# A change to a kernel

A Trainium2 kernel in raw Bass. Each change is traced through the code before it is run; then its result is given, and at the end why.

## The inputs

From the reference program:

~~~python
kernel_name = 'mk_early_fusion_d1_tok_img1024_r4_8daf4b'
~~~

The reference program's inputs, by name, type and shape:

~~~text
x: float32 [32, 3, 96, 96]
txt: float32 [32, 32, 256]
L0_tok_ln1_g: float32 [768]
L0_tok_ln1_b: float32 [768]
L0_tok_W_proj: float32 [768, 256]
L0_tok_b_proj: float32 [256]
L0_tok_ln2_g: float32 [256]
L0_tok_ln2_b: float32 [256]
L0_tok_cls_token: float32 [1, 1, 256]
L0_tok_pos_emb: float32 [1, 37, 256]
L0_attn_q_w: float32 [16, 64, 256]
L0_attn_q_b: float32 [16, 1, 64]
L0_attn_k_w: float32 [16, 64, 256]
L0_attn_k_b: float32 [16, 1, 64]
L0_attn_v_w: float32 [16, 64, 256]
L0_attn_v_b: float32 [16, 1, 64]
L0_attn_l_w: float32 [256, 1024]
L0_attn_l_b: float32 [1, 256]
L0_ffn_w_g: float32 [256, 8]
L0_ffn_c_fc: float32 [8, 256, 1024]
L0_ffn_c_proj: float32 [8, 1024, 256]
~~~

## The kernel

This version passes the check below. Parts that the changes do not touch are left out, as marked.

~~~python
from contextlib import ExitStack
import concourse.bass as bass
from concourse import mybir
F32 = mybir.dt.float32
F32R = mybir.dt.float32r
BF16 = mybir.dt.bfloat16
I32 = mybir.dt.int32
U32 = mybir.dt.uint32
ALU = mybir.AluOpType
ACT = mybir.ActivationFunctionType
AX = mybir.AxisListType.X
BATCH, SEQ, D = 32, 69, 256
NPATCH, NTXT, PD = 36, 32, 768
HEADS, HD = 16, 64
NEXP, FF, TOPK = 8, 1024, 2
TOKENS = BATCH * SEQ
CAP = TOPK * 5 * TOKENS // (4 * NEXP)
CAP += CAP % 2
# ... lines 19 to 22 left out
KF = FF // 128
PAIRS = HEADS // 2
PT = BATCH * NPATCH // 128
PIECE = 3 * HEADS * HD // 6
A_LN = 3
PBUF = 5
WARM = 4
NOW = 3
BPG = 4
GROUPS = BATCH // BPG
GT = BPG * SEQ
TPG = 3
TR = GT // TPG
TILES = GROUPS * TPG
NQKV = 3 * PAIRS
UNITS = 2 * BPG
BANKS = 4
EARLY = 4
LEAD = 2
RING = 4
EACH = 2 * BPG
# ... lines 44 to 51 stand in the diff
SPOTS = NEXP * PARTS * XT
PICKS = 11
PLACED = 4
SPREAD = 4
FOUND = 4
FAR = 1 << 15
def runs(first, count):
    found = []
    for b in range(BPG):
        n = 0
        while n < count:
            t, r = divmod(b * SEQ + first + n, TR)
            m = min(count - n, TR - r)
            found.append((b, n, r, t, m))
            n += m
    return found
def patch_runs(p):
    found = []
    for n in range(p * 128, (p + 1) * 128):
        b, r = divmod(n, NPATCH)
        t, row = divmod(b * SEQ + 1 + r, TR)
# ... lines 73 to 98 left out
def wait(eng, sem, step, f):
    assert step.k is None or f(step.i) >= 0
    if step.k is not None or f(step.i) > 0:
        eng.wait_ge(sem, step.of(f))
def wait_apart(eng, sem, step, f):
    wait(eng, sem, step, f)
    if step.k is not None:
        eng.nop(nofuse=True)
def bank_uses():
# ... lines 108 to 113 left out
    return {use: (n % BANKS, n // BANKS + 1) for n, use in enumerate(order)}
# ... lines 115 to 137 left out
def program(nc, patches, txt, ln1_g, ln1_b, w_proj, b_proj, ln2_g, ln2_b, cls, pos,
# ... lines 139 to 142 left out
    with ctx:
        def sb(name, shape, dt=F32, stack=ctx):
            return stack.enter_context(nc.sbuf_tensor(name, shape, dt))
        def sem(name):
            return ctx.enter_context(nc.semaphore(name))
# ... lines 148 to 155 left out
        xg = [held[0:XR, i * XT * ROW:(i + 1) * XT * ROW].rearrange("p (t n) -> p t n", n=ROW) for i in range(2)]
# ... lines 157 to 160 left out
        ones = sb("ones", [TR, XR], BF16)
# ... lines 162 to 167 left out
        spot = sb("spot", [TR, XR])
        place_of = sb("place_of", [XR, NEXP, XT])
# ... lines 170 to 180 left out
        part = sb("part", [TR, TOPK, TPG, NEXP])
# ... lines 182 to 184 left out
        carry = sb("carry", [XR, CHOICES])
# ... lines 186 to 189 left out
        in_row = sb("in_row", [TR, TPG * TOPK, XR], BF16)
        in_tile = sb("in_tile", [TR, TPG * TOPK, XT])
        tile_id = sb("tile_id", [TR, TPG * TOPK, PARTS, XT])
        in_spot = sb("in_spot", [TR, TPG * TOPK, NEXP, PARTS * XT], BF16)
        table = sb("table", [XR, TOPK * NEXP, PARTS, XT])
        token = sb("token", [XR, TOPK * NEXP, XT])
        second = sb("second", [XR, NEXP, XT])
        found = sb("found", [XR, NEXP, XT])
        found_ix = [sb(f"found_ix{i}", [XR, XT], I32) for i in range(2)]
        bmem = ctx.enter_context(ExitStack())
        wq_hi = sb("wq_hi", [128, KD, NQKV * 128], F32R, bmem)
        wq_lo = sb("wq_lo", [128, KD, NQKV * 128], F32R, bmem)
        wl_hi = sb("wl_hi", [128, PAIRS, D], F32R, bmem)
        wl_lo = sb("wl_lo", [128, PAIRS, D], F32R, bmem)
        qkv = [sb(f"qkv{i}", [128, 3, GT], F32, bmem) for i in range(RING)]
        with ExitStack() as rmem:
            raw0 = sb("raw0", [128, PAIRS * D + KP * D + 3 * PD], F32, rmem)
# ... lines 207 to 213 stand in the diff
        bq_sb = sb("bq_sb", [128, NQKV], F32, bmem)
        bl_sb = sb("bl_sb", [128, KD], F32, bmem)
        wg_sb = sb("wg_sb", [128, KD, NEXP], F32, bmem)
        wg_mid = sb("wg_mid", [128, KD, NEXP], F32, bmem)
        part_of = sb("part_of", [128, 128], F32, bmem)
        z_stat = sb("z_stat", [128, 6], F32, bmem)
        z_mv = [sb(f"z_mv{i}", [128, 2], F32, bmem) for i in range(2)]
        z_rs = [sb(f"z_rs{i}", [128, 1], F32, bmem) for i in range(2)]
        z_row = [sb(f"z_row{i}", [128, D], F32, bmem) for i in range(4)]
        g2_sb = sb("g2_sb", [128, D], F32, bmem)
        b2_sb = sb("b2_sb", [128, D], F32, bmem)
        bp_sb = sb("bp_sb", [2, D], F32, bmem)
        with ExitStack() as amem:
            pT_hi0 = sb("pT_hi0", [128, KP, 128], F32R, amem)
            pT_lo0 = sb("pT_lo0", [128, KP, 128], F32R, amem)
            a_stat = sb("a_stat", [128, 2, 6], F32, amem)
            a_mv = [sb(f"a_mv{i}", [128, 2], F32, amem) for i in range(4)]
            a_var = [sb(f"a_var{i}", [128, 1], F32, amem) for i in range(4)]
            stat_row = [sb(f"stat_row{i}", [2, 128], F32, amem) for i in range(2)]
            gain_bias = sb("gain_bias", [128, KP, 2], F32, amem)
            sums = sb("sums", [2, D], F32, amem)
            g1_sb = sb("g1_sb", [128, KP], F32, amem)
            b1_sb = sb("b1_sb", [128, KP], F32, amem)
            pT_hi = [pT_hi0, sb("pT_hi1", [128, KP, 128], F32R, amem)]
            pT_lo = [pT_lo0, sb("pT_lo1", [128, KP, 128], F32R, amem)]
            spin = sb("spin", [128, D], BF16, amem)
        flat0 = raw0[:, :]
        wq_raw = raw1[:, :].rearrange("p (k n) -> p k n", k=KD)
        wl_raw = flat0[:, 0:PAIRS * D].rearrange("p (k n) -> p k n", k=PAIRS)
        at = PAIRS * D
        wp_raw = flat0[:, at:at + KP * D].rearrange("p (k n) -> p k n", k=KP)
        at += KP * D
        patch = [flat0[:, at + i * PD:at + (i + 1) * PD] for i in range(3)] + [qkv[2 + i][:, :, :].rearrange("p c n -> p (c n)")[:, 0:PD] for i in range(2)]
        at += 2 * PD
        wp_hi = ctx0[0][:, :, :].rearrange("p c n -> p (c n)")[:, 0:KP * D].rearrange("p (k n) -> p k n", k=KP)
        wp_lo = ctx0[1][:, :, :].rearrange("p c n -> p (c n)")[:, 0:KP * D].rearrange("p (k n) -> p k n", k=KP)
# ... lines 250 to 261 stand in the diff
            xn = sb("xn", [TR, TPG, D], F32, smem)
            n_stat = sb("n_stat", [TR, TPG, 6], F32, smem)
            n_mv = sb("n_mv", [TR, TPG, 2], F32, smem)
            n_rs = sb("n_rs", [TR, TPG], F32, smem)
        bmem.close()
        with ExitStack() as cmem:
            raw_fc = sb("raw_fc", [128, KD, FF], F32, cmem)
            raw_pj = sb("raw_pj", [128, KF, D], F32, cmem)
            fc_hi = sb("fc_hi", [128, KD, FF], F32R, cmem)
            fc_lo = sb("fc_lo", [128, KD, FF], F32R, cmem)
            pj_hi = sb("pj_hi", [128, KF, D], F32R, cmem)
            pj_lo = sb("pj_lo", [128, KF, D], F32R, cmem)
            xe_hi = sb("xe_hi", [128, KD, CAP], F32R, cmem)
            xe_lo = sb("xe_lo", [128, KD, CAP], F32R, cmem)
# ... lines 276 to 282 stand in the diff
        s_wql = [sem(f"s_wql{i}") for i in range(6)]
        s_patch = [sem(f"s_patch{i}") for i in range(PBUF)]
        s_rows = [sem(f"s_rows{i}") for i in range(4)]
        s_spin, s_zeros, s_half, s_masks, s_n_rs, s_m_rs = (
            sem(n) for n in ("s_spin", "s_zeros", "s_half", "s_masks", "s_n_rs", "s_m_rs"))
        s_a_ln, s_a_std, s_z_rs, s_turned, s_stat, s_pT, s_pT_hi, s_pT_lo, s_z, s_z1, s_z_ln, s_zmul, s_zrow = (
            sem(n) for n in ("s_a_ln", "s_a_std", "s_z_rs", "s_turned", "s_stat", "s_pT", "s_pT_hi", "s_pT_lo", "s_z", "s_z1", "s_z_ln",
                             "s_zmul", "s_zrow"))
        s_wp_hi, s_wp_lo, s_wq_hi, s_wq_lo, s_wq_lo2, s_wl_hi, s_wl_lo, s_gb, s_cs, s_sums = (
            sem(n) for n in ("s_wp_hi", "s_wp_lo", "s_wq_hi", "s_wq_lo", "s_wq_lo2", "s_wl_hi", "s_wl_lo", "s_gb", "s_cs", "s_sums"))
        s_full = [sem(f"s_full{i}") for i in range(BANKS)]
        s_free = [sem(f"s_free{i}") for i in range(BANKS)]
        s_h, s_n_ln, s_xn, s_xT_hi, s_xT_lo = (sem(n) for n in ("s_h", "s_n_ln", "s_xn", "s_xT_hi", "s_xT_lo"))
        s_vt, s_score, s_top, s_sub, s_exp, s_zs, s_zi, s_val, s_ctx, s_c_hi, s_c_lo = (
            sem(n) for n in ("s_vt", "s_score", "s_top", "s_sub", "s_exp", "s_zs", "s_zi", "s_val", "s_ctx", "s_c_hi", "s_c_lo"))
        s_begun = sem("s_begun")
        s_h2, s_h2_out, s_m_ln, s_x2 = (sem(n) for n in ("s_h2", "s_h2_out", "s_m_ln", "s_x2"))
        s_pick, s_place, s_found, s_found_ix, s_chosen, s_rank, s_gap, s_egap, s_prob, s_ids, s_sent = (
            sem(n) for n in ("s_pick", "s_place", "s_found", "s_found_ix", "s_chosen", "s_rank", "s_gap", "s_egap",
                             "s_prob", "s_ids", "s_sent"))
        s_reach, s_in_row, s_spread, s_blank, s_parts = (
            sem(n) for n in ("s_reach", "s_in_row", "s_spread", "s_blank", "s_parts"))
        s_half_mid, s_half_gelu, s_half_hi, s_half_lo = (sem(n) for n in ("s_half_mid", "s_half_gelu", "s_half_hi", "s_half_lo"))
        s_part_of, s_wg_mid, s_last, s_denom, s_share = (sem(n) for n in ("s_part_of", "s_wg_mid", "s_last", "s_denom", "s_share"))
# ... lines 307 to 314 stand in the diff
            return bank, lambda i: USE[(kind, i + shift, c)][1]
        def f32(ap):
            return ap.bitcast(F32)
        every = rows[:, :, :].rearrange("p (g t) d -> p t g d", t=TPG)
        block = ctx.enter_context(nc.Block())
        @block.sync
        def _(sp):
            def load_patch(i):
                sp.dma_start(patch[i], patches[i]).then_inc(s_patch[i], 16)
            def load_wq(n):
                w = slice(n * PIECE, (n + 1) * PIECE)
                sp.dma_start(wq_raw[:, :, w], w_qkv.rearrange("(k p) n -> p k n", p=128)[:, :, w]).then_inc(s_wql[n], 16)
            def move_rows(i):
                sp.wait_ge(s_zrow, i + 1)
                for n, m, t, r in PATCH_RUNS[i]:
                    sp.dma_start(rows[r:r + m, t, :], z_row[i % 4][n:n + m, :]).then_inc(s_rows[i % 4], 16)
            sp.dma_start(ident[:, :], ident_in).then_inc(s_ident, 16)
            load_patch(0)
# ... lines 333 to 336 left out
            sp.wait_ge(s_zeros, 1)
# ... lines 338 to 346 left out
            for b in range(BPG):
                t, r = divmod(b * SEQ, TR)
# ... lines 349 to 404 left out
            sp.wait_ge(s_added, 16 * XT * NEXP)
        @block.gpsimd
        def _(pool):
# ... lines 408 to 412 left out
            pool.memset(pos_sb[:, :, :], 0.0).then_inc(s_zeros, 1)
# ... lines 414 to 419 left out
            pool.iota(carry[:, :], pattern=[[CAP - 1, TOPK], [0, NEXP]], base=0, channel_multiplier=0,
# ... lines 421 to 425 left out
            pool.iota(place_of[:, :, :], pattern=[[0, NEXP], [XR, XT]], base=0, channel_multiplier=1,
                      allow_small_or_imprecise_dtypes=True).then_inc(s_masks, 1)
            pool.iota(begins[:, :], pattern=[[XR, XT + 1]], base=0, channel_multiplier=0,
                      allow_small_or_imprecise_dtypes=True).then_inc(s_masks, 1)
            pool.iota(spot[:, :], pattern=[[1, XR]], base=-XR, channel_multiplier=0,
# ... lines 431 to 434 left out
            pool.memset(begins[:, XT:XT + 1], float(CAP)).then_inc(s_masks, 1)
# ... lines 436 to 439 left out
            def add_positions(st, shift):
                g = st.of(lambda i: i + shift)
                r = rows[:, g * TPG:(g + 1) * TPG, 0:D] if st.k is None else rows[:, bass.ds(g * TPG, TPG), 0:D]
                pool.tensor_tensor(r, r, pos_sb[:, :, :], ALU.add).then_inc(s_h, 1)
# ... lines 444 to 449 left out
            def shift_rows(i):
                z = z_row[i % 4][:, :]
                pool.wait_ge(s_zmul, i + 1)
                pool.tensor_tensor(z, z, b2_sb[:, :], ALU.add).then_inc(s_zrow, 1)
# ... lines 454 to 492 left out
            def root_mid(st, shift):
                if st.i + shift >= 1:
                    wait_apart(pool, s_sent, st, lambda i: 16 * (i + shift))
                root(m_rs[:, :], st, s_m_ln, lambda i: 3 * (i + shift + 1), s_m_rs)
# ... lines 497 to 499 left out
            def weigh(st, shift):
# ... lines 501 to 509 left out
                pool.tensor_tensor(prob[:, 1, :], prob[:, 0, :], e_gap[:, :], ALU.mult).then_inc(s_prob, 1)
                before(3)
                for k in range(TOPK):
                    pool.tensor_tensor(part[:, k, :, :], chosen[:, :, k, :],
                                       prob[:, k, :].unsqueeze(2).broadcast_to([TR, TPG, NEXP]), ALU.mult).then_inc(s_prob, 1)
                before(5)
                pool.tensor_tensor(sent[:, :, D + 1:], part[:, 0, :, :], part[:, 1, :, :], ALU.add).then_inc(s_prob, 1)
# ... lines 517 to 522 left out
            def spread(st, shift):
# ... lines 524 to 531 left out
                for n in range(PARTS):
                    pool.tensor_tensor(tile_id[:, :, n, :].rearrange("p (t k) s -> p t k s", k=TOPK),
                                       in_tile[:, :, :].rearrange("p (t k) s -> p t k s", k=TOPK),
                                       parts_of[:, t, n:n + 1].unsqueeze(3).broadcast_to([TR, TPG, TOPK, XT]), ALU.mult)\
# ... lines 536 to 540 left out
                pool.tensor_tensor(in_spot[:, :, :, :],
# ... lines 542 to 544 left out
                                   .broadcast_to([TR, TPG * TOPK, NEXP, PARTS * XT]), ALU.mult).then_inc(s_spread, 1)
            def weigh_last():
# ... lines 547 to 551 left out
                pool.tensor_tensor(gap[:, :], gap[:, :], m_rs[:, :], ALU.mult).then_inc(s_gap, 1)
# ... lines 553 to 555 left out
                pool.tensor_tensor(prob[:, 1, :], prob[:, 0, :], e_gap[:, :], ALU.mult).then_inc(s_share, 1)
                pool.wait_ge(s_share, 2)
                for k in range(TOPK):
                    pool.tensor_tensor(part[:, k, :, :], chosen[:, :, k, :],
                                       prob[:, k, :].unsqueeze(2).broadcast_to([TR, TPG, NEXP]), ALU.mult).then_inc(s_prob, 1)
                before(2)
                pool.tensor_tensor(sent[:, :, D + 1:], part[:, 0, :, :], part[:, 1, :, :], ALU.add).then_inc(s_prob, 1)
# ... lines 563 to 583 left out
            for i in range(2):
                pool.memset(xg[i][:, :, :], 0.0).then_inc(s_zeros, 1)
            pool.wait_ge(s_zeros, 3)
            pool.memset(xg[0][:, :, D:D + 1].bitcast(I32), FAR).then_inc(s_blank, 1)
            root_mid(Step(GROUPS), -1)
            weigh_last()
            spread(Step(GROUPS), -1)
            def fetch(st, shift):
                p = (st.i + shift) % 2
                if st.k is not None or st.i + shift > 0:
                    pool.memset(xg[p][:, :, D:D + 1].bitcast(I32), FAR).then_inc(s_blank, 1)
                wait(pool, s_blank, st, lambda i: i + shift + 1)
                wait_apart(pool, s_found_ix, st, lambda i: i + shift + 1)
                for t, n in enumerate(SIZES):
                    pool.indirect_dma_start(xg[p][0:n, t, :], None, x2_dram,
                                            bass.IndirectOffsetOnAxis(ap=found_ix[p][0:n, t:t + 1].bitcast(U32), axis=0),
                                            bounds_check=TOKENS - 1, oob_is_err=False).then_inc(s_xg[p][t * 2 // XT], 16)
                    if t == 0 and st.k is None and st.i + shift == 0:
                        pool.sem_inc(s_begun, 1)
            pool.wait_ge(s_sent, 16 * (GROUPS - 1))
            pool.wait_ge(s_last, 32)
            fetch(Step(0), 0)
            def stage_d(st):
                p = st.i % 2
                wait_apart(pool, s_added, st, lambda i: 16 * XT * i)
                if st.i == 0:
                    pool.wait_ge(s_h2_out, 16 * GROUPS)
                if st.i + 1 < NEXP:
                    fetch(st, 1)
                for t, n in enumerate(SIZES):
                    wait_apart(pool, s_yrow, st, lambda i: XT * i + t + 1)
                    pool.indirect_dma_start(out, bass.IndirectOffsetOnAxis(ap=xg[p][0:n, t, D:D + 1].bitcast(U32), axis=0),
                                            yrow[p][0:n, t, :], None, bounds_check=TOKENS - 1, oob_is_err=False,
                                            compute_op=ALU.add).then_inc(s_added, 16)
            sweep(pool, stage_d, NEXP, 1, 1, 2)
        @block.scalar
        def _(act):
            def high_patches(i):
                act.wait_ge(s_pT, i + 1)
                if i >= 2:
                    act.wait_ge(s_z, i - 1)
                for h in range(2):
                    act.activation(pT_hi[i % 2][:, 3 * h:3 * h + 3, :],
                                   pair[i % 2][:, h, 0:384].rearrange("p (k n) -> p k n", k=3), ACT.Copy).then_inc(s_pT_hi, 1)
            def put_stats(i):
# ... lines 629 to 631 left out
                act.activation(stat_row[i % 2][:, :], vt_ps[0:2, 0:128], ACT.Copy).then_inc(s_stat, 1)
            def scale_rows(i):
# ... lines 634 to 636 left out
                act.activation(z, z, ACT.Copy, scale=z_rs[i % 2][:, 0:1]).then_inc(s_zmul, 1)
# ... lines 638 to 641 left out
            def high_wq(n):
                w = slice(n * PIECE, (n + 1) * PIECE)
                act.wait_ge(s_wql[n], 16)
                act.activation(wq_hi[:, :, w], wq_raw[:, :, w], ACT.Copy).then_inc(s_wq_hi, 1)
# ... lines 646 to 651 left out
            def put_xT(st, shift, blocks=range(KD)):
                for c in blocks:
                    bank, nth = use("xt", st, shift, c)
                    wait(act, s_full[bank], st, nth)
                    act.activation(xT_hi[(st.i + shift) % 2][:, c, :], shared[bank][:, 0:GT], ACT.Copy).then_inc(s_xT_hi, 1)
# ... lines 657 to 661 left out
            def put_ctx(st, u):
                wait(act, s_ctx, st, lambda i: UNITS * i + u + 1)
                act.activation(ctx_hi[st.i % 2][:, u, :], ct_ps[:, 0:GT], ACT.Copy).then_inc(s_c_hi, 1)
# ... lines 665 to 673 left out
            def put_x2T(st, shift):
                for c in range(KD):
                    bank, nth = use("x2t", st, shift, c)
                    wait(act, s_full[bank], st, nth)
                    act.activation(x2T[:, c, :], shared[bank][:, 0:GT], ACT.Copy).then_inc(s_free[bank], 1)
# ... lines 679 to 681 left out
            for k in range(KP):
                act.activation(wp_hi[:, k, :], wp_raw[:, k, :], ACT.Copy, scale=g1_sb[:, k:k + 1]).then_inc(s_wp_hi, 1)
            for i in range(PT):
# ... lines 685 to 703 left out
                if i >= PT - 2:
                    act.wait_ge(s_wll, 16)
                    w = slice((i - PT + 2) * 4, (i - PT + 3) * 4)
                    act.activation(wl_hi[:, w, :], wl_raw[:, w, :], ACT.Copy).then_inc(s_wl_hi, 1)
# ... lines 708 to 714 left out
            def take_rows():
                act.wait_ge(s_m_ln, 3 * (GROUPS - 1) + 1)
                for n, (a, b) in enumerate(((0, 1), (1, TPG))):
                    bank, nth = USE[("ytr", GROUPS - 1, n)]
                    copied = act.activation(h2[:, a:b, :], shared[bank][0:TR, 0:(b - a) * D].rearrange("p (t d) -> p t d", d=D),
                                            ACT.Copy).then_inc(s_free[bank], 1)
# ... lines 721 to 750 left out
            def split_fc(st, shift, q):
                wait(act, s_fcl, st, lambda i: 16 * (i + shift + 1))
                wait(act, s_mid, st, lambda i: KF * (i + shift))
                w = slice(q * FF // 4, (q + 1) * FF // 4)
                act.activation(fc_hi[:, :, w], raw_fc[:, :, w], ACT.Copy).then_inc(s_fc_hi, 1)
            def split_pj(st, q):
                wait(act, s_pjl, st, lambda i: 16 * (i + 1))
                wait(act, s_y, st, lambda i: XT * i)
                w = slice(q * KF // 4, (q + 1) * KF // 4)
                act.activation(pj_hi[:, w, :], raw_pj[:, w, :], ACT.Copy).then_inc(s_pj_hi, 1)
            def put_xe(st, shift):
                for n in range(2 * KD):
                    c, h = n // 2, n % 2
                    wait(act, s_xe, st, lambda i: 2 * KD * (i + shift) + n + 1)
                    bank = (vt_ps, ct_ps)[h]
                    a, b = HALVES[h]
                    act.activation(xe_hi[:, c, a:b], bank[:, 0:b - a], ACT.Copy).then_inc(s_xe_hi, 1)
            for q in range(4):
                split_fc(Step(0), 0, q)
            def put_first(h):
                a, b = HALVES[h]
                for c in range(KD):
                    act.wait_ge(s_xe, KD * h + c + 1)
                    act.activation(xe_hi[:, c, a:b], (vt_ps, ct_ps)[c][:, 0:b - a], ACT.Copy).then_inc(s_xe_hi, 1)
# ... lines 775 to 777 left out
                if f >= 2:
                    act.wait_ge(s_half_lo, f - 1)
                act.activation(act_f[f % 2][:, a:b], pair[f % 2][:, 0, 0:b - a], ACT.Gelu).then_inc(s_half_gelu, 1)
            put_first(0)
            for f in range(EARLY):
                first_gelu(f)
            put_first(1)
            for f in range(EARLY, KF):
                first_gelu(f)
            def stage_d(st):
                first = st.i == 0 and st.k is None
                for f in range(KF):
                    wait(act, s_mid, st, lambda i: KF * i + f + 1)
                    wait(act, s_act_lo, st, lambda i: KF * i + f - 1)
                    if first and f < 2:
                        act.wait_ge(s_half_lo, KF - 1 + f)
                    for h, (a, b) in list(enumerate(HALVES))[first:]:
                        gelu = act.activation(act_f[f % 2][:, a:b], pair[f % 2][:, h, 0:b - a], ACT.Gelu)
# ... lines 796 to 805 stand in the diff
            def norm_patches(i):
                dve.wait_ge(s_patch[i % PBUF], 16 * (i // PBUF + 1))
                x = patch[i % PBUF]
                for h in range(2):
                    stats = dve.bn_stats(a_stat[:, h, :], x[:, h * 384:(h + 1) * 384])
                stats.then_inc(s_a_ln, 1)
                if i >= 4:
                    dve.wait_ge(s_turned, i - 3)
                dve.wait_ge(s_a_ln, A_LN * i + 1)
                dve.bn_aggr(a_mv[i % 4][:, :], a_stat[:, :, :].rearrange("p a b -> p (a b)")).then_inc(s_a_ln, 1)
                dve.wait_ge(s_a_ln, A_LN * i + 2)
                dve.tensor_scalar(a_var[i % 4][:, :], a_mv[i % 4][:, 1:2], EPS, None, ALU.add).then_inc(s_a_ln, 1)
            def low_patches(i):
                for h in range(2):
                    dve.wait_ge(s_pT_hi, 2 * i + h + 1)
                    dve.tensor_tensor(pT_lo[i % 2][:, 3 * h:3 * h + 3, :],
                                      pair[i % 2][:, h, 0:384].rearrange("p (k n) -> p k n", k=3),
                                      f32(pT_hi[i % 2][:, 3 * h:3 * h + 3, :]), ALU.subtract).then_inc(s_pT_lo, 1)
            def norm_z(i):
# ... lines 825 to 834 left out
                dve.scalar_tensor_tensor(z_rs[p][:, :], a_var[i % 4][:, :], EPS, z_mv[p][:, 1:2], ALU.mult, ALU.add).then_inc(s_z_ln, 1)
# ... lines 836 to 838 left out
                dve.scalar_tensor_tensor(z, raw, z_mv[p][:, 0:1], g2_sb[:, :], ALU.subtract, ALU.mult).then_inc(s_z1, 1)
# ... lines 840 to 844 left out
            def norm_in(st, shift):
                src = rows_of(st, shift)
                wait(dve, s_h, st, lambda i: i + shift + 1)
                for t in range(TPG):
                    stats = dve.bn_stats(n_stat[:, t, :], src[t])
# ... lines 850 to 855 left out
                dve.tensor_scalar(n_rs[:, :], n_mv[:, :, 1], EPS, None, ALU.add).then_inc(s_n_ln, 1)
# ... lines 857 to 860 left out
            def norm_in_end(st, shift):
                src = rows_of(st, shift)
                wait(dve, s_n_rs, st, lambda i: i + shift + 1)
                for t in range(TPG):
                    done = dve.tensor_scalar(xn[:, t, :], src[t], n_mv[:, t, 0:1], n_rs[:, t:t + 1],
                                             ALU.subtract, ALU.mult)
# ... lines 867 to 876 left out
            def take_max(st, u):
                sc = pair[0][0:SEQ, :, 0:GT].rearrange("s e (q k) -> s e q k", k=SEQ)
                tp = top[:, :].rearrange("s (e q) -> s e q", e=2)
# ... lines 880 to 884 left out
                dve.tensor_tensor(ex, sc, tp.unsqueeze(3).broadcast_to([SEQ, 2, BPG, SEQ]), ALU.subtract)\
                    .then_inc(s_sub, 1)
            def sum_exp(st, u):
                wait(dve, s_exp, st, lambda i: UNITS * i + u + 1)
                dve.tensor_reduce(zsum[:, :], expo[u % 2][:, :, :], AX, ALU.add).then_inc(s_zs, 1)
                wait(dve, s_zs, st, lambda i: UNITS * i + u + 1)
                dve.reciprocal(zinv[:, :], zsum[:, :]).then_inc(s_zi, 1)
            def weigh_values(st, u):
# ... lines 893 to 895 left out
                zi = zinv[:, :].rearrange("s (e q) -> s q e", e=2).unsqueeze(3).broadcast_to([SEQ, BPG, 2, HD])
                dve.tensor_tensor(vals[u % 2][:, :, :].rearrange("s (q e) d -> s q e d", e=2),
                                  vt_ps[0:SEQ, :].rearrange("s (q e d) -> s q e d", e=2, d=HD), zi, ALU.mult)\
# ... lines 899 to 908 left out
            def norm_last():
                last = GROUPS - 1
                for n, tiles in enumerate((range(1), range(1, TPG))):
                    bank, nth = USE[("ytr", last, n)]
                    dve.wait_ge(s_full[bank], nth)
                    for t in tiles:
                        at = (t - tiles[0]) * D
                        stats = dve.bn_stats(m_stat[:, t, :], shared[bank][0:TR, at:at + D])
                stats.then_inc(s_m_ln, 1)
                dve.wait_ge(s_m_ln, 3 * last + 1)
                for t in range(TPG):
                    stats = dve.bn_aggr(m_mv[:, t, :], m_stat[:, t, :])
                stats.then_inc(s_m_ln, 1)
                dve.wait_ge(s_m_ln, 3 * last + 2)
                dve.tensor_scalar(m_rs[:, :], m_mv[:, :, 1], EPS, None, ALU.add).then_inc(s_m_ln, 1)
# ... lines 924 to 926 left out
            def residual(st, shift):
                g = st.of(lambda i: i + shift)
                parts = ((0, 1), (1, TPG))
                for n, (a, b) in enumerate(parts):
                    bank, nth = use("ytr", st, shift, n)
                    wait(dve, s_full[bank], st, nth)
                    src = rows[:, g * TPG + a:g * TPG + b, 0:D] if st.k is None else rows[:, bass.ds(g * TPG + a, b - a), 0:D]
                    dve.tensor_tensor(h2[:, a:b, :], shared[bank][0:TR, 0:(b - a) * D].rearrange("p (t d) -> p t d", d=D),
                                      src, ALU.add).then_inc(s_free[bank], 1)
            def norm_mid(st, shift):
# ... lines 937 to 940 left out
                for t in range(TPG):
                    stats = dve.bn_stats(m_stat[:, t, :], h2[:, t, :])
                stats.then_inc(s_m_ln, 1)
                wait_apart(dve, s_m_ln, st, lambda i: 3 * (i + shift) + 1)
                for t in range(TPG):
                    stats = dve.bn_aggr(m_mv[:, t, :], m_stat[:, t, :])
                stats.then_inc(s_m_ln, 1)
                wait(dve, s_m_ln, st, lambda i: 3 * (i + shift) + 2)
                dve.tensor_scalar(m_rs[:, :], m_mv[:, :, 1], EPS, None, ALU.add).then_inc(s_m_ln, 1)
            def norm_mid_end(st, shift):
                wait(dve, s_m_rs, st, lambda i: i + shift + 1)
                wait(dve, s_h2, st, lambda i: i + shift + 1)
                for t in range(TPG):
                    done = dve.tensor_scalar(sent[:, t, 0:D], h2[:, t, :], m_mv[:, t, 0:1], m_rs[:, t:t + 1],
                                             ALU.subtract, ALU.mult)
# ... lines 956 to 963 left out
            def pick(st, shift, k):
                at = 6 * k
                src = (logits, rest)[k][:, :, :]
# ... lines 967 to 978 left out
                dve.tensor_reduce(best[:, k, :], src, AX, ALU.max).then_inc(s_pick, 1)
                before(at + 1)
                dve.tensor_tensor(is_top[:, :, :], src, wide(best[:, k, :]), ALU.is_equal).then_inc(s_pick, 1)
                before(at + 2)
                dve.scalar_tensor_tensor(cand[:, :, :], is_top[:, :, :], -float(NEXP), expert[:, :, :], ALU.mult, ALU.add)\
# ... lines 984 to 987 left out
                dve.scalar_tensor_tensor(chosen[:, :, k, :], expert[:, :, :], -float(NEXP), wide(first[:, k, :]),
                                         ALU.add, ALU.is_equal).then_inc(s_pick, 1)
                before(at + 5)
                if k == 0:
                    dve.scalar_tensor_tensor(rest[:, :, :], chosen[:, :, 0, :], -3.0e38, logits[:, :, :], ALU.mult, ALU.add)\
                        .then_inc(s_pick, 1)
                else:
                    dve.tensor_tensor(chosen_b[:, :, :], chosen[:, :, :, :].rearrange("p t k e -> p t (k e)"),
                                      sign[:, :, :].rearrange("p k e -> p (k e)").unsqueeze(1)
                                      .broadcast_to([TR, TPG, CHOICES]), ALU.mult).then_inc(s_chosen, 1)
            def take_counts(st, shift):
                bank, nth = use("rank", st, shift, 0)
                wait(dve, s_full[bank], st, nth)
                dve.tensor_tensor(rank[:, :, :], shared[bank][0:TR, 0:TPG * CHOICES].rearrange("p (t c) -> p t c", c=CHOICES),
                                  carry[0:TR, :].unsqueeze(1).broadcast_to([TR, TPG, CHOICES]), ALU.add).then_inc(s_rank, 1)
                wait(dve, s_rank, st, lambda i: i + shift + 1)
                dve.tensor_tensor(carry[:, :], carry[:, :], shared[bank][0:XR, TPG * CHOICES:(TPG + 1) * CHOICES], ALU.add)\
                    .then_inc(s_free[bank], 1)
            def put_place(st, shift):
# ... lines 1007 to 1010 left out
                dve.tensor_tensor(rank[:, :, :], rank[:, :, :], chosen[:, :, :, :].rearrange("p t k e -> p t (k e)"), ALU.mult)\
                    .then_inc(s_place, 1)
                before(1)
                dve.tensor_reduce(place[:, :], rank[:, :, :].rearrange("p t (k e) -> p (t k) e", e=NEXP), AX, ALU.add)\
# ... lines 1015 to 1019 left out
            def put_row(st, shift):
# ... lines 1021 to 1024 left out
                dve.tensor_reduce(tile_no[:, :], reached[:, :, 0:XT], AX, ALU.add).then_inc(s_place, 1)
                before(3)
                dve.scalar_tensor_tensor(row_no[:, :], tile_no[:, :], -float(XR), place[:, :], ALU.mult, ALU.add)\
                    .then_inc(s_place, 1)
                before(4)
                dve.tensor_tensor(in_row[:, :, :], row_no[:, :].unsqueeze(2).broadcast_to([TR, TPG * TOPK, XR]),
                                  spot[:, :].unsqueeze(1).broadcast_to([TR, TPG * TOPK, XR]), ALU.is_equal).then_inc(s_in_row, 1)
                wait(dve, s_free[bank], st, nth)
            def add_table(st, shift):
# ... lines 1034 to 1036 left out
                dve.tensor_tensor(flat, flat, shared[bank][0:XR, 0:TOPK * SPOTS], ALU.add).then_inc(s_free[bank], 1)
# ... lines 1038 to 1044 left out
            dve.tensor_scalar(gain_bias[:, :, 0], g1_sb[:, :], -1.0, None, ALU.mult).then_inc(s_gb, 1)
            dve.tensor_copy(gain_bias[:, :, 1], b1_sb[:, :]).then_inc(s_gb, 1)
            for k in range(KP):
                dve.wait_ge(s_wp_hi, k + 1)
                dve.scalar_tensor_tensor(wp_lo[:, k, :], wp_raw[:, k, :], g1_sb[:, k:k + 1], f32(wp_hi[:, k, :]),
                                         ALU.mult, ALU.subtract).then_inc(s_wp_lo, 1)
# ... lines 1051 to 1053 left out
            dve.tensor_tensor(sums[:, :], lone[1][0:2, 0:D], bp_sb[:, :], ALU.add).then_inc(s_sums, 1)
# ... lines 1055 to 1129 left out
            wide = [XR, NEXP, XT]
# ... lines 1131 to 1135 left out
            dve.scalar_tensor_tensor(token[:, :, :], table[:, :, 0, :], 128.0, table[:, :, 1, :], ALU.mult, ALU.add)\
                .then_inc(s_found, 1)
            dve.wait_ge(s_found, 2)
            dve.tensor_tensor(second[:, :, :], second[:, :, :], token[:, NEXP:, :], ALU.mult).then_inc(s_found, 1)
            dve.wait_ge(s_found, 3)
            dve.scalar_tensor_tensor(found[:, :, :], token[:, 0:NEXP, :], float(FAR), second[:, :, :], ALU.add, ALU.add)\
                .then_inc(s_found, 1)
            dve.wait_ge(s_found, FOUND)
            def index(st, shift):
                e = st.of(lambda i: i + shift)
                src = found[:, e, :] if st.k is None else found[:, bass.ds(e, 1), :].rearrange("p o t -> p (o t)")
                dve.tensor_copy(found_ix[(st.i + shift) % 2][:, :], src).then_inc(s_found_ix, 1)
# ... lines 1148 to 1152 left out
            def low_pj(st, q):
                wait(dve, s_pj_hi, st, lambda i: 4 * i + q + 1)
                w = slice(q * KF // 4, (q + 1) * KF // 4)
                dve.tensor_tensor(pj_lo[:, w, :], raw_pj[:, w, :], f32(pj_hi[:, w, :]), ALU.subtract).then_inc(s_pj_lo, 1)
            def low_xe(st, shift, c):
                for h in range(2):
                    n = 2 * c + h
                    a, b = HALVES[h]
                    wait(dve, s_xe_hi, st, lambda i: 2 * KD * (i + shift) + n + 1)
                    dve.tensor_tensor(xe_lo[:, c, a:b], (vt_ps, ct_ps)[h][:, 0:b - a], f32(xe_hi[:, c, a:b]), ALU.subtract)\
                        .then_inc(s_xe_lo, 1)
# ... lines 1164 to 1166 left out
            def low_first(h):
                a, b = HALVES[h]
                for c in range(KD):
                    dve.wait_ge(s_xe_hi, KD * h + c + 1)
                    dve.tensor_tensor(xe_lo[:, c, a:b], (vt_ps, ct_ps)[c][:, 0:b - a], f32(xe_hi[:, c, a:b]), ALU.subtract)\
                        .then_inc(s_xe_lo, 1)
            def first_act(f):
                a, b = HALVES[0]
                dve.wait_ge(s_half_gelu, f + 1)
                dve.tensor_copy(act_hi[:, f, a:b], act_f[f % 2][:, a:b]).then_inc(s_half_hi, 1)
                dve.wait_ge(s_half_hi, f + 1)
                dve.tensor_tensor(act_lo[:, f, a:b], act_f[f % 2][:, a:b], f32(act_hi[:, f, a:b]), ALU.subtract)\
                    .then_inc(s_half_lo, 1)
            low_first(0)
            dve.wait_ge(s_h2_out, 16 * GROUPS)
            for f in range(EARLY):
                first_act(f)
            low_first(1)
            for f in range(EARLY, KF):
                first_act(f)
            def stage_d(st):
                p = st.i % 2
                col = D + 1 + st.of(lambda i: i)
                if st.i + 1 < NEXP:
                    index(st, 1)
                def put_y(t):
# ... lines 1193 to 1199 stand in the diff
                    if f == 0:
                        wait(dve, s_y, st, lambda i: XT * i)
                    dve.tensor_copy(act_hi[:, f, w], act_f[f % 2][:, w]).then_inc(s_act_hi, 1)
                    wait(dve, s_act_hi, st, lambda i: KF * i + f + 1)
                    dve.tensor_tensor(act_lo[:, f, w], act_f[f % 2][:, w], f32(act_hi[:, f, w]), ALU.subtract)\
                        .then_inc(s_act_lo, 1)
                    if f < 4:
                        low_pj(st, f)
                more = st.i + 1 < NEXP
                for t in range(XT // 2):
                    if more:
                        low_fc(st, 1, t)
                    put_y(t)
                if more:
                    low_fc(st, 1, 3)
                    low_xe(st, 1, 0)
                put_y(3)
# ... lines 1217 to 1220 left out
                wait(dve, s_added, st, lambda i: 16 * XT * i)
# ... lines 1222 to 1225 left out
        def _(pe):
            def three(dst, terms, first=True, last=True):
                for n, (l_hi, l_lo, r_hi, r_lo) in enumerate(terms):
# ... lines 1229 to 1308 left out
            def turn_values(m):
# ... lines 1310 to 1312 left out
                for b in range(BPG):
                    done = pe.transpose(vt_ps[0:SEQ, b * 128:(b + 1) * 128], qkv[m % RING][:, 2, b * SEQ:(b + 1) * SEQ],
                                        ident[:, :])
                done.then_inc(s_vt, 1)
            def score(m):
# ... lines 1318 to 1320 left out
                for b in range(BPG):
                    s = slice(b * SEQ, (b + 1) * SEQ)
                    for e in range(2):
                        r = slice(HD * e, HD * (e + 1))
                        done = pe.matmul(pair[0][0:SEQ, e, s], qkv[m % RING][r, 1, s], qkv[m % RING][r, 0, s],
                                         start=True, stop=True)
                done.then_inc(s_score, 1)
            def context(st, u):
# ... lines 1329 to 1331 left out
                for b in range(BPG):
                    for e in range(2):
                        done = pe.matmul(ct_ps[HD * e:HD * (e + 1), b * SEQ:(b + 1) * SEQ], vals[u % 2][:, 2 * b + e, :],
# ... lines 1335 to 1370 left out
            def turn_y(st, shift):
                taken(st, "proj", shift, range(KD))
                for n, tiles in enumerate((range(1), range(1, TPG))):
# ... lines 1374 to 1395 left out
            def count(st, shift):
# ... lines 1397 to 1402 left out
                for b in range(TPG):
                    done = pe.matmul(shared[bank][0:XR, TPG * CHOICES:(TPG + 1) * CHOICES], ones[:, :],
                                     chosen_b[:, b, :], start=(b == 0), stop=(b == TPG - 1))
                done.then_inc(s_full[bank], 1)
            def tabulate(st, shift):
# ... lines 1408 to 1410 left out
                for k in range(TOPK):
                    for t in range(TPG):
                        c = t * TOPK + k
                        done = pe.matmul(shared[bank][0:XR, k * SPOTS:(k + 1) * SPOTS], in_row[:, c, :],
# ... lines 1415 to 1493 left out
            def turn_slots(st, shift, c):
                p = (st.i + shift) % 2
                for h in range(2):
                    n = 2 * c + h
                    wait(pe, s_xg[p][h], st, lambda i: 16 * XT // 2 * ((i + shift) // 2 + 1))
                    wait(pe, s_xe_lo, st, lambda i: 2 * KD * (i + shift) + n - 1)
                    for t in range(XT // 2):
                        m = SIZES[3 * h + t]
                        done = pe.transpose((vt_ps, ct_ps)[h][:, t * XR:t * XR + m],
                                            xg[p][0:m, 3 * h + t, c * 128:(c + 1) * 128], ident[0:m, 0:m])
                    done.then_inc(s_xe, 1)
            def turn_first(h):
                pe.wait_ge(s_xg[0][h], 16 * XT // 2)
                for c in range(KD):
                    if h:
                        pe.wait_ge(s_xe_lo, c + 1)
                    for t in range(XT // 2):
                        m = SIZES[3 * h + t]
                        done = pe.transpose((vt_ps, ct_ps)[c][:, t * XR:t * XR + m],
                                            xg[0][0:m, 3 * h + t, c * 128:(c + 1) * 128], ident[0:m, 0:m])
                    done.then_inc(s_xe, 1)
            def multiply(st, t, blocks):
                r = slice(t * XR, t * XR + SIZES[t])
# ... lines 1517 to 1522 stand in the diff
                return three(pair[f % 2][:, h, 0:b - a],
                             [(fc_hi[:, k, w], fc_lo[:, k, w], xe_hi[:, k, a:b], xe_lo[:, k, a:b]) for k in range(KD)])
            def expand_first(f):
                if f >= 2:
                    pe.wait_ge(s_half_gelu, f - 1)
                expand(f, 0).then_inc(s_half_mid, 1)
            turn_first(0)
            pe.wait_ge(s_fc_hi, 4)
            for _ in range(8):
                pe.matmul(pair[0][:, 0, 0:D], fc_hi[:, 0, 0:128], fc_hi[:, 0, 0:D], start=True, stop=True)
            pe.wait_ge(s_xe_lo, KD)
            pe.wait_ge(s_fc_lo, 4)
            for f in range(EARLY):
                expand_first(f)
            turn_first(1)
            for f in range(EARLY, KF):
                expand_first(f)
            def stage_d(st):
                first = st.i == 0 and st.k is None
                wait(pe, s_xe_lo, st, lambda i: 2 * KD * (i + 1))
                wait(pe, s_fc_lo, st, lambda i: 4 * (i + 1))
                for f in range(KF):
                    wait(pe, s_gelu, st, lambda i: KF * i + f - 1)
                    if f == 0:
                        wait(pe, s_yrow, st, lambda i: XT * i - 2)
                    for h in range(first, 2):
                        done = expand(f, h)
                    done.then_inc(s_mid, 1)
                wait(pe, s_pj_lo, st, lambda i: 4 * (i + 1))
                if first:
                    pe.wait_ge(s_half_lo, KF)
                for t in range(2):
                    wait(pe, s_yrow, st, lambda i: XT * i + t - 1)
                together = 1 if st.i == NEXP - 1 and st.k is None else 2
                for f in range(KF):
                    wait(pe, s_act_lo, st, lambda i: KF * i + f + 1)
                    for t in range(together):
                        done = multiply(st, t, range(f, f + 1))
                        if f == KF - 1:
                            done.then_inc(s_y, 1)
                for t in range(together, 2):
                    multiply(st, t, range(KF)).then_inc(s_y, 1)
                for t in range(2, XT):
                    if t in (3, 4) and st.i + 1 < NEXP:
# ... lines 1567 to 1573 stand in the diff
           L0_attn_v_w, L0_attn_v_b, L0_attn_l_w, L0_attn_l_b, L0_ffn_w_g, L0_ffn_c_fc, L0_ffn_c_proj):
    import numpy as np
    import concourse.bacc as bacc
    from concourse.bass_utils import run_bass_kernel_spmd
    def blocks(w):
        return np.asarray(w).reshape(PAIRS, 128, -1)
    TOKEN_NO = np.arange(TOKENS).reshape(TILES, TR).T
    side = 96 // 16
    p = np.asarray(x).reshape(BATCH, 3, side, 16, side, 16).transpose(0, 2, 4, 3, 5, 1)
    p = p.reshape(PT, 128, PD)
    q, k, v = blocks(L0_attn_q_w), blocks(L0_attn_k_w), blocks(L0_attn_v_w)
    w_qkv = np.stack([q, k, v], 1).reshape(NQKV, 128, D).transpose(2, 0, 1).reshape(D, NQKV * 128)
    q, k, v = blocks(L0_attn_q_b), blocks(L0_attn_k_b), blocks(L0_attn_v_b)
    b_qkv = np.stack([q, k, v], 1).reshape(NQKV, 128).T
    inputs = dict(
        patches=p, txt=txt, ln1_g=np.asarray(L0_tok_ln1_g).reshape(KP, 128).T,
        ln1_b=np.asarray(L0_tok_ln1_b).reshape(KP, 128).T, w_proj=L0_tok_W_proj,
        b_proj=np.asarray(L0_tok_b_proj).reshape(1, D), ln2_g=np.asarray(L0_tok_ln2_g).reshape(1, D),
# ... lines 1592 to 1604 left out
    return r.results[0]["out"].reshape(BATCH, SEQ, D)
~~~

## The check

Each version is built for the chip and then run in the instruction-level simulator with its race detector on. The run must end, and the outputs must be finite and agree with the reference within bounds. A version can fail by a data race, a semaphore race, a deadlock, NaN or inf, wrong values, a read of memory that it has not written, or a refusal by the build. The simulator fills memory that was never written with NaN and refuses most reads of bytes that still belong to an earlier tile.

## Change 1, to the kernel above

~~~diff
--- before.py
+++ after.py
@@ -44,8 +44,9 @@
 ALL = UNITS * GROUPS
 ROW = D + 1 + NEXP
 XT = 6
-XR = -(-CAP // (2 * XT)) * 2
+XR = 128
 SIZES = [min(XR, CAP - t * XR) for t in range(XT)]
+SHORT = SIZES[-1]
 HALVES = ((0, XT // 2 * XR), (XT // 2 * XR, CAP))
 CHOICES = TOPK * NEXP
 PARTS = 2
@@ -207,7 +208,11 @@
         ctx1 = [sb(f"ctx1_{i}", [128, PAIRS, GT], F32R, bmem) for i in range(2)]
         h2 = sb("h2", [128, TPG, D], F32, bmem)[0:TR, :, :]
         yT = sb("yT", [128, KD, GT], F32, bmem)
-        sb("rest_of_raw0", [128, 152], F32, bmem)
+        top = sb("top", [SEQ, EACH], F32, bmem)
+        m_stat = sb("m_stat", [TR, TPG, 6], F32, bmem)
+        m_mv = sb("m_mv", [TR, TPG, 2], F32, bmem)
+        m_rs = sb("m_rs", [TR, TPG], F32, bmem)
+        sb("rest_of_raw0", [128, 104], F32, bmem)
         raw1 = sb("raw1", [128, KD * NQKV * 128], F32, bmem)
         ctx0 = [sb(f"ctx0_{i}", [128, PAIRS, GT], F32R, bmem) for i in range(2)]
         ctx_hi, ctx_lo = [ctx0[0], ctx1[0]], [ctx0[1], ctx1[1]]
@@ -250,12 +255,8 @@
         with ExitStack() as smem:
             expo = [sb(f"expo{i}", [SEQ, EACH, SEQ], F32, smem) for i in range(2)]
             vals = [sb(f"vals{i}", [SEQ, EACH, HD], F32, smem) for i in range(2)]
-            top = sb("top", [SEQ, EACH], F32, smem)
             zsum = sb("zsum", [SEQ, EACH], F32, smem)
             zinv = sb("zinv", [SEQ, EACH], F32, smem)
-            m_stat = sb("m_stat", [TR, TPG, 6], F32, smem)
-            m_mv = sb("m_mv", [TR, TPG, 2], F32, smem)
-            m_rs = sb("m_rs", [TR, TPG], F32, smem)
             xT_hi = [sb(f"xT_hi{i}", [128, KD, GT], F32R, smem) for i in range(2)]
             xT_lo = [sb(f"xT_lo{i}", [128, KD, GT], F32R, smem) for i in range(2)]
             x2T = raw1[:, KD * GT:2 * KD * GT].rearrange("p (k n) -> p k n", k=KD)
@@ -276,7 +277,9 @@
             act_f = [sb(f"act_f{i}", [128, CAP], F32, cmem) for i in range(2)]
             act_hi = sb("act_hi", [128, KF, CAP], F32R, cmem)
             act_lo = sb("act_lo", [128, KF, CAP], F32R, cmem)
+            act_short = sb("act_short", [128, KF, 2, 64], F32R, cmem)
             yrow = [sb(f"yrow{i}", [XR, XT, D], F32, cmem) for i in range(2)]
+            y_low = sb("y_low", [SHORT, D], F32, cmem)
         s_const, s_wp, s_gain, s_bp, s_small, s_wll, s_pos, s_ident, s_class, s_text = (
             sem(n) for n in ("s_const", "s_wp", "s_gain", "s_bp", "s_small", "s_wll", "s_pos", "s_ident", "s_class", "s_text"))
         s_texts = sem("s_texts")
@@ -307,8 +310,9 @@
         s_fcl, s_pjl, s_fc_hi, s_fc_lo, s_pj_hi, s_pj_lo = (
             sem(n) for n in ("s_fcl", "s_pjl", "s_fc_hi", "s_fc_lo", "s_pj_hi", "s_pj_lo"))
         s_xg = [[sem(f"s_xg{i}_{h}") for h in range(2)] for i in range(2)]
-        s_xe, s_xe_hi, s_xe_lo, s_mid, s_gelu, s_act_hi, s_act_lo, s_y, s_yrow, s_added = (
-            sem(n) for n in ("s_xe", "s_xe_hi", "s_xe_lo", "s_mid", "s_gelu", "s_act_hi", "s_act_lo", "s_y", "s_yrow", "s_added"))
+        s_xe, s_xe_hi, s_xe_lo, s_mid, s_gelu, s_act_hi, s_act_lo, s_y, s_yrow, s_added, s_y_low, s_y_sum, s_short = (
+            sem(n) for n in ("s_xe", "s_xe_hi", "s_xe_lo", "s_mid", "s_gelu", "s_act_hi", "s_act_lo", "s_y", "s_yrow", "s_added",
+                             "s_y_low", "s_y_sum", "s_short"))
         y_banks = [lone[0], lone[1], pair[0][:, 0, :], pair[0][:, 1, :], lone[0], lone[1]]
         def use(kind, step, shift, c):
             bank = USE[(kind, step.i + shift, c)][0]
@@ -796,10 +800,18 @@
                     gelu.then_inc(s_gelu, 1)
                     if f < 4:
                         split_pj(st, f)
+                wait(act, s_act_lo, st, lambda i: KF * (i + 1))
+                wait(act, s_y, st, lambda i: XT * i)
+                for n, part in enumerate((act_hi, act_lo)):
+                    copied = act.activation(act_short[:, :, n, 0:SHORT], f32(part[:, :, CAP - SHORT:CAP]), ACT.Copy)
+                copied.then_inc(s_short, 1)
                 if st.i + 1 < NEXP:
                     for q in range(4):
                         split_fc(st, 1, q)
                     put_xe(st, 1)
+                wait(act, s_y, st, lambda i: XT * (i + 1))
+                wait(act, s_yrow, st, lambda i: XT * i)
+                act.activation(y_low[:, :], y_banks[XT - 1][64:64 + SHORT, 0:D], ACT.Copy).then_inc(s_y_low, 1)
             sweep(act, stage_d, NEXP, 1, 1, 2)
         @block.vector
         def _(dve):
@@ -1193,7 +1205,13 @@
                     wait(dve, s_y, st, lambda i: XT * i + t + 1)
                     n = SIZES[t]
                     w = xg[p][0:n, t, col:col + 1] if st.k is None else xg[p][0:n, t, bass.ds(col, 1)]
-                    dve.tensor_scalar(yrow[p][0:n, t, :], y_banks[t][0:n, 0:D], w, None, ALU.mult).then_inc(s_yrow, 1)
+                    src = y_banks[t][0:n, 0:D]
+                    if t == XT - 1:
+                        wait(dve, s_y_low, st, lambda i: i + 1)
+                        src = yrow[p][0:n, t, :]
+                        dve.tensor_tensor(src, y_banks[t][0:n, 0:D], y_low[:, :], ALU.add).then_inc(s_y_sum, 1)
+                        wait(dve, s_y_sum, st, lambda i: i + 1)
+                    dve.tensor_scalar(yrow[p][0:n, t, :], src, w, None, ALU.mult).then_inc(s_yrow, 1)
                 w = slice(*HALVES[1]) if st.i == 0 and st.k is None else slice(0, CAP)
                 for f in range(KF):
                     wait(dve, s_gelu, st, lambda i: KF * i + f + 1)
@@ -1517,6 +1535,13 @@
                 return three(y_banks[t][0:SIZES[t], 0:D],
                              [(act_hi[:, f, r], act_lo[:, f, r], pj_hi[:, f, :], pj_lo[:, f, :]) for f in blocks],
                              first=blocks[0] == 0, last=blocks[-1] == KF - 1)
+            def multiply_short(st):
+                wait(pe, s_short, st, lambda i: i + 1)
+                for f in range(KF):
+                    for n, w in enumerate((pj_hi, pj_lo)):
+                        done = pe.matmul(y_banks[XT - 1][:, 0:D], act_short[:, f, :, :].rearrange("p n s -> p (n s)"), w[:, f, :],
+                                         start=(f == 0 and n == 0), stop=(f == KF - 1 and n == 1))
+                return done
             def expand(f, h):
                 a, b = HALVES[h]
                 w = slice(f * 128, (f + 1) * 128)
@@ -1567,7 +1592,8 @@
                         turn_slots(st, 1, t - 3)
                     if t >= 4:
                         wait(pe, s_yrow, st, lambda i: XT * i + t - 3)
-                    multiply(st, t, range(KF)).then_inc(s_y, 1)
+                    done = multiply(st, t, range(KF)) if t < XT - 1 else multiply_short(st)
+                    done.then_inc(s_y, 1)
             sweep(pe, stage_d, NEXP, 1, 1, 2)
 def kernel(x, txt, L0_tok_ln1_g, L0_tok_ln1_b, L0_tok_W_proj, L0_tok_b_proj, L0_tok_ln2_g, L0_tok_ln2_b,
            L0_tok_cls_token, L0_tok_pos_emb, L0_attn_q_w, L0_attn_q_b, L0_attn_k_w, L0_attn_k_b,
~~~

### Trace

1. The hunks, in order.
- `XR = 128`, new `SHORT`: shapes of `xg`, `yrow`, `ones`, `spot`, `in_row`, `table`, plus `SIZES` and `HALVES`.
- `top`, `m_stat`, `m_mv`, `m_rs` are allocated in `bmem`; `rest_of_raw0` goes from 152 to 104.
- The same four leave `smem`.
- New `act_short` [128, KF, 2, 64] F32R and `y_low` [SHORT, D] in `cmem`.
- New semaphores `s_y_low`, `s_y_sum`, `s_short`.
- ScalarE `stage_d`: two copies into `act_short`, one copy from `lone[1]` into `y_low`.
- VectorE `put_y`: an add for t = 5.
- TensorE `multiply_short`, into `y_banks[5]`, which is `lone[1]`.
- TensorE `stage_d` calls it for t = 5.

2. Constants. TOKENS = 2208; CAP = 2·5·2208 // 32 = 22080 // 32 = 690. Old XR = ceil(690/12)·2 = 116, SIZES = five of 116 and 110. New SIZES = five of 128 and 50, SHORT = 50, HALVES = (0, 384), (384, 690). `turn_slots` writes columns `t * XR:t * XR + m` up to 384 for h = 0 and 256 + 50 = 306 for h = 1, matching `b - a` and inside 512 columns. `begins` holds 0, 128, …, 640 and then CAP, so the tiles follow XR.

3. Does the region over `raw0` keep its size? `raw0` is 2048 + 1536 + 2304 = 5888 words. `ctx1` 2·8·276 = 4416, `h2` 768, `yT` 552, old rest 152: sum 5888. New words: `top` 8, `m_stat` 18, `m_mv` 6, `m_rs` 3 = 35, and 35 + 104 = 139, not 152. With each tensor rounded to 8 words the four take 8 + 24 + 8 + 8 = 48, and 48 + 104 = 152. The allocator's rounding is not printed; either way the total is at most 5888, and `raw1` follows them in the same stack.

4. What lies under the four moved tensors? Words 5736 to about 5784 of `raw0`, inside `patch[2]` (5120 to 5888), which is loaded by DMA and read by `norm_patches` and by TensorE. `take_max` writes `top` only after scores, which depend on projected rows, and `m_stat` is written later still. `patch[2]` serves i = 2 and 7; the lines that order the last read of patch 7 before group 0's `top` are left out. `yT` already ends inside `patch[2]` at 5736 and is written later than `top`, so this stays an open possibility only. After `bmem.close()`, `m_rs` sits at byte offset about 49152 + 16384 + 13248 + 23100 ≈ 101900 of that region and is still read in `weigh_last`. In `cmem`, the six weight buffers take 49152, `xe` 11040, `act_f` 5520, `act_hi` 22080 (to 87792), `act_lo` to 109872. So `m_rs` now lies under `act_lo`, whose first write in `first_act` comes after the gathers, which follow `weigh_last` and `spread` through `s_found_ix`. That dependence closes it.

5. Space. `cmem` grows by 8·2·64·4 = 4096 bytes for `act_short` and 1024 for `y_low`; `yrow` is unchanged per partition. The sum is 109872 + 4096 + 12288 + 1024 = 127280 bytes, below `bmem`, whose `raw1` and `ctx0` alone carry it past 130000. The persistent tensors grow by a few hundred bytes (`in_row` 6·12·2 = 144, `spot` 48, `ones` 24); their total is left out and cannot be formed.

6. Ordering of the `act_short` writes. At i = 0 ScalarE waits `s_act_lo >= 8`, the eighth subtract on VectorE, which itself waited on `s_act_hi`. Columns 640 to 690 fall in `HALVES[1]`, the slice `w` written in the first stage, so the source is written. `s_y >= 6i` covers the previous `multiply_short`: 0, 18 at i = 3, 42 at i = 7. VectorE's next write of `act_hi` waits `s_y >= 6(i+1)`, which follows `s_short >= i + 1`. Both directions hold.

7. Who writes every byte that `multiply_short` reads? The copy writes `act_short[:, :, n, 0:SHORT]`, columns 0 to 49 of 64, for n = 0 and 1. The matmul's stationary operand is `act_short[:, f, :, :].rearrange("p n s -> p (n s)")`, all 128 columns. Columns 50 to 63 and 114 to 127 are read. No printed line writes them under the name `act_short`: the diff adds the buffer and holds no memset, and the only memsets near that point are for `xg`. `act_short` begins about 109872 bytes in, where `bmem` held `raw1` (from about 102300 to 126900), that is `wq_raw` and the views on it. At i = 0, f = 0, n = 0 the first matmul therefore reads 28 columns per partition that still belong to `raw1`, which the simulator refuses, on every schedule.

8. If that read were allowed, would the values survive? Stationary column j feeds output partition j only. Partitions 0 to 49 hold hi·(pj_hi + pj_lo) and 64 to 113 hold lo·(pj_hi + pj_lo); the stale columns reach partitions 50 to 63 and 114 to 127, which neither `y_banks[t][0:n]` nor `[64:64 + SHORT]` reads. The sum is arithmetically right, so the fault is the read itself and not the output.

9. PSUM group. `start` is set on the first matmul over all 128 partitions, and the Trainium skill, page "PSUM — Partial Sum Buffer", states that this clears the written-bits of the bank in the quadrants written; the other 15 accumulate. Writing 128 partitions assumes `lone[1]` has them; its allocation is left out. TensorE waits `s_yrow >= 6i + 2`, the read of tile 1 from `lone[1]`.

10. `y_low`. ScalarE waits `s_y >= 6(i+1)` and `s_yrow >= 6i`, which covers the previous add. VectorE waits `s_y_low >= i + 1` before touching `lone[1]`, so the two engines do not meet in the bank. The add has one PSUM input and one SBUF input from partition 0, which is legal. `s_y_sum` orders the in-place scale. The next stage's tile 1 waits `s_yrow >= 6(i+1)`. The ScalarE copy starts at partition 64, a quadrant start.

11. Deadlock? `s_short` is raised before `split_fc` and `put_xe`, needing only VectorE's f loop. `put_xe` needs `turn_slots` at t = 3 and 4, issued before t = 5. ScalarE then waits `s_y >= 6`, needing `s_yrow >= 2`. No cycle shows; the order of `put_y(4)` and `put_y(5)` is left out.

12. Weighing. The read in step 7 is certain and arrives at expert 0's last tile. An earlier race on `top` over `patch[2]`, or a space refusal, is possible but rests on unprinted lines. The forecast is a refused read of bytes of `act_short` that were never written under that name.

Verdict before the run: it reads memory that it has not written, or goes out of bounds (chance of passing: 17 in 100).

### Result

The version read memory that it had not written, or went out of bounds.

~~~text
RuntimeError: Attempt to read data for sbuf tensor act_short (id: 135) accessed memory that's potentially conflicting with
  - raw1 (line 146, 
~~~

## Trying a fix

Step 7 found it: the refused tensor `act_short` is the stationary operand of `multiply_short`, and `raw1` still owns columns 50 to 63 of each 64-column half. Those columns need one ordered, finite write; ScalarE's existing waits already order columns 626 to 640 of `act_hi` and `act_lo` as its source.

~~~diff
--- before.py
+++ after.py
@@ -804,4 +804,6 @@
                 wait(act, s_y, st, lambda i: XT * i)
                 for n, part in enumerate((act_hi, act_lo)):
+                    if first:
+                        act.activation(act_short[:, :, n, SHORT:64], f32(part[:, :, CAP - 64:CAP - SHORT]), ACT.Copy)
                     copied = act.activation(act_short[:, :, n, 0:SHORT], f32(part[:, :, CAP - SHORT:CAP]), ACT.Copy)
                 copied.then_inc(s_short, 1)
~~~

The two added copies write 14 columns per half before `s_short` rises, and later stages leave them alone, so all 128 stationary columns are written. Their results land in PSUM partitions 50 to 63 and 114 to 127, which nobody reads. No buffer or semaphore count changes. The remaining risk is a fault after the first short tile, in the new `y_low` exchange or the left-out `put_y` order; both look sound, so a pass is likely. Chance of passing: 87 in 100.

The patched version passed the check.

The run confirms that the two extra copies at expert 0 let every read of `act_short` pass the check, and that `y_low` and the `put_y` order, partly guessed at, hold there; the patched version was not run on a chip. The patch removes the read that the simulator refused and takes back none of the change; it adds two small ScalarE copies before `s_short`. It only quiets the check: the values it writes reach output partitions that nothing reads, so the results that are used are the same with and without it. It relies on `sweep`, left out, to run stage 0 unrolled; the same copies in every stage would not.

## Why change 1 failed

The deciding rule is the simulator's, shown by the message: in reused SBUF, bytes not yet written under the new name still belong to the earlier tensor, and the simulator refuses most reads of them, this matmul's among them. Before the change, tile 5 went through `multiply`, whose stationary operands are slices of `act_hi` and `act_lo` that end at CAP. They have no padding, and the VectorE loop writes all of their columns.

Only the checker objects (not run on a chip): the Trainium skill, page "TensorE: Matmul & The Clock Gate", defines the product as `lhsT.T @ rhs`, so stale columns stay in their own output partitions, which neither `put_y` nor the `y_low` copy reads.

The trace in hindsight. Step 7 decided it, and its offset sums placed `act_short` over the right tensor.

Steps 3, 4, 5, 9 and 11 rested partly on unprinted matter: allocator rounding, the order of patch 7's last read against `top`, the persistent total, the shape of `lone[1]`, the order of the last `put_y` calls. The version built, which settles space. The patched version keeps the moved `top` and `m_rs` and the same waits, so the simulator found no race or cycle there; that settles nothing about the chip. The trace named no second fault, and the run showed none.

To carry over. When a new buffer is padded beyond the data (64 columns for 50) and an instruction reads the full padded shape, compare the written slice with the read slice. For the reads that the simulator refuses, which are most, either the instruction must leave the padding out of its read, or, in reused SBUF, the padding needs a write under the new name, ordered before the first read, even if its results are discarded.
